# A change to a kernel

A Trainium2 kernel in raw Bass. Each change is traced through the code before it is run; then its result is given, and at the end why.

## The inputs

From the reference program:

~~~python
kernel_name = 'mk_flamingo_gated_d4_seqx_r8_8317c4'
~~~

The reference program's inputs, by name, type and shape:

~~~text
x: float32 [4, 256, 128]
ctx_1024: float32 [4, 256, 128]
mask_1x1xSxS2_ik1: int32 [1, 1, 256, 256]
g_xattn: float32 [4]
g_ffn: float32 [4]
L0_xattn_wq: float32 [128, 128]
L0_xattn_wk: float32 [128, 128]
L0_xattn_wv: float32 [128, 128]
L0_xattn_wo: float32 [128, 128]
L0_ffn_classifier_weight: float32 [40, 128]
L0_ffn_e_score_correction_bias: float32 [40]
L0_ffn_gate_up_proj: float32 [40, 128, 128]
L0_ffn_down_proj: float32 [32, 128, 64]
L1_xattn_Wq: float32 [128, 128]
L1_xattn_bq: float32 [128]
L1_xattn_Wk: float32 [128, 128]
L1_xattn_bk: float32 [128]
L1_xattn_Wv: float32 [128, 128]
L1_xattn_bv: float32 [128]
L1_xattn_Wo: float32 [128, 128]
L1_xattn_bo: float32 [128]
L1_ffn_gate_w: float32 [16, 128]
L1_ffn_w_gate_up: float32 [16, 128, 128]
L1_ffn_w_down: float32 [16, 64, 128]
L1_ffn_shared_w_gate: float32 [352, 128]
L1_ffn_shared_w_up: float32 [352, 128]
L1_ffn_shared_w_down: float32 [128, 352]
L1_ffn_shared_gate_w: float32 [1, 128]
L2_xattn_w_q: float32 [128, 128]
L2_xattn_w_kv: float32 [128, 16]
L2_xattn_w_o: float32 [128, 128]
L2_ffn_ws1: float32 [128, 128]
L2_ffn_bs1: float32 [128]
L2_ffn_ws2: float32 [128, 128]
L2_ffn_bs2: float32 [128]
L2_ffn_We1: float32 [31, 128, 128]
L2_ffn_Be1: float32 [31, 128]
L2_ffn_We2: float32 [31, 128, 128]
L2_ffn_Be2: float32 [31, 128]
L2_ffn_Wr: float32 [128, 31]
L2_ffn_br: float32 [31]
L3_xattn_wq: float32 [128, 128]
L3_xattn_bq: float32 [128]
L3_xattn_wk: float32 [128, 128]
L3_xattn_bk: float32 [128]
L3_xattn_wv: float32 [128, 128]
L3_xattn_bv: float32 [128]
L3_xattn_wo: float32 [128, 128]
L3_xattn_bo: float32 [128]
L3_ffn_Wg: float32 [128, 8]
L3_ffn_W1: float32 [8, 128, 256]
L3_ffn_b1: float32 [8, 256]
L3_ffn_W2: float32 [8, 256, 128]
L3_ffn_b2: float32 [8, 128]
~~~

## The kernel

This version passes the check below. Parts that the changes do not touch are left out, as marked.

~~~python
from contextlib import ExitStack
import numpy as np
import concourse.bass as bass
from concourse import mybir
B, S, D, H, HD = 4, 256, 128, 16, 8
N = B * S
P = 128
NT = N // P
TB = S // P
NHALF, HALF = 2, 512
PARTS = 3
PAIRS = ((0, 0), (0, 1), (1, 0), (1, 1), (0, 2), (2, 0))
QUERY_ORDER = sorted(enumerate(PAIRS), key=lambda pair: pair[1][0])
KROWS = 96
SROWS = KROWS + PARTS
TOPLAGS = 5
BAND = 32
EP = 32
RING = 4
KEPT = 4
NEG = -1.0e30
FLAG = -3.0e38
LN_EPS = 1e-5
MASKED = -10000.0
ROUTE = [dict(E=40, SM=40, K=6, ENT=16), dict(E=17, SM=16, K=2, ENT=11),
         dict(E=31, SM=31, K=3, ENT=32), dict(E=8, SM=8, K=2, ENT=16)]
GLU_COLS, MLP_COLS = 3 * P, 2 * P + 1
R_REAL = 32
SHARED_TILES = 3
SCALE = [None, 1.0 / HD ** 0.5, 1.0, 1.0 / HD ** 0.5]
C_ID, C_DFT, C_INV, C_BLK, C_DPOS, C_IOTA, C_ID3, C_BAND = 0, 128, 640, 1408, 1424, 1425, 1433, 1465
C_ALL = C_BAND + TB * S
def even(L):
    return ROUTE[L]["E"] + ROUTE[L]["E"] % 2
def build(nc, t, out):
    f32, f32r, bf16, i32, u32 = mybir.dt.float32, mybir.dt.float32r, mybir.dt.bfloat16, mybir.dt.int32, mybir.dt.uint32
    ALU, ACT, AX = mybir.AluOpType, mybir.ActivationFunctionType, mybir.AxisListType
    ctx = ExitStack()
    with ctx:
        def sb(name, shape, dt=f32):
            return ctx.enter_context(nc.sbuf_tensor(name, shape, dt))
        def sem(name):
            return ctx.enter_context(nc.semaphore(name))
# ... lines 44 to 50 left out
        ctxT = sb("ctxT", [P, N])
        consts = sb("consts", [P, C_ALL])
        ident = consts[:, C_ID:C_ID + P]
        identb = sb("identb", [P, P], bf16)
        ones_row = sb("ones_row", [1, P])
        ones_col = sb("ones_col", [P, 1])
# ... lines 57 to 69 left out
        wr = [sb(f"wr{L}", [P, even(L)]) for L in range(4)]
        wrpair = [sb(f"wrpair{L}", [P, 2 * even(L)], f32r) for L in range(4)]
        br2 = sb("br2", [P, ROUTE[2]["E"]])
        cbias = sb("cbias", [P, ROUTE[0]["E"]])
        b2 = {L: sb(f"b2_{L}", [PARTS * EP, P]) for L in (2, 3)}
        b2part = {L: sb(f"b2part{L}", [PARTS * EP, PARTS, P], bf16) for L in (2, 3)}
        rmax = sb("rmax", [P, NT])
        rsum = sb("rsum", [P, NT])
        rrec = sb("rrec", [P, NT])
        top8 = sb("top8", [P, NT, 8])
        gzero = sb("gzero", [P, NT])
        zsg = sb("zsg", [P, NT])
        ring = sb("ring", [P, RING, GLU_COLS])
        qf, kf = sb("qf", [P, N]), sb("kf", [P, N])
        qp, kp = sb("qp", [P, PARTS, N], bf16), sb("kp", [P, PARTS, N], bf16)
        qst, kst = sb("qst", [P, H, N], bf16), sb("kst", [P, H, N], bf16)
        vall = sb("vall", [P, NT, H, 32])
        pT = sb("pT", [P, 8, 2 * S])
        negmax = sb("negmax", [P, B, TB, H])
        nmrest = sb("nmrest", [P, TB, 4])
        nmpart = sb("nmpart", [P, 4 * B, TB, PARTS, 4], bf16)
        nmT = sb("nmT", [TB * PARTS * 4, 4 * B, P], bf16)
        oT = sb("oT", [P, 4 * S])
        orec = sb("orec", [P, TB, H])
        ocor = sb("ocor", [P, TB, H, 9])
        ocomb = sb("ocomb", [P, TB, H, 9])
        emask = sb("emask", [P, B, TB, H])
        onrm = xn
        onT = qf
        act_out, hid = pT[:, 0:2, :], pT[:, 2:4, :]
        routing = pT[:, :, :].rearrange("p a n -> p (a n)")
        shifted, probs, flagged, picked = (routing[:, n * NT * 40:(n + 1) * NT * 40].rearrange("p (t e) -> p t e", t=NT)
                                           for n in range(4))
        ranked = shifted
        wtab, wrest = (pT[:, 4, n * NT * EP:(n + 1) * NT * EP].rearrange("p (t e) -> p t e", t=NT) for n in range(2))
        wpart = pT[:, 5, 0:NT * PARTS * EP // 2].bitcast(bf16).rearrange("p (t a e) -> p t a e", t=NT, a=PARTS)
        wT = pT[0:PARTS * EP, 6, :].bitcast(bf16)
        rest = pT[:, 0, :]
        yT = oT
        pick64 = qf[0:PARTS * EP, :].bitcast(bf16)
        mask_i = qp[:, 0:2, :].rearrange("p a n -> p (a n)").bitcast(i32).rearrange("p (a k n) -> p a k n", a=2, k=TB)
        negq = ctx_tok[:, 4:8, :].rearrange("p a n -> p (a n)").bitcast(bf16).rearrange("p (a k n) -> p a k n", a=2, k=TB)
        negk = sb("negk", [P, TB, S], bf16)
        maskedT = ctx_tok[:, 0:4, :].rearrange("p a n -> p (a n)").rearrange("p (k n) -> p k n", k=TB)
        umask = consts[:, C_DFT:C_DFT + B * TB * H * 9].rearrange("p (b q n) -> p b q n", b=B, q=TB)
        negfloor = sb("negfloor", [P, TB])
        dft_in = kf
        kfreq = qf[:, :].rearrange("p (a n) -> p a n", a=2)
        prod = pT[:, 0:5, :]
        b2rest = pT[0:PARTS * EP, 7, 0:P]
        small = pT[:, 5, :]
        corr8 = small[:, 0:32].rearrange("p (b n) -> p b n", b=B)
        lag8 = small[:, 32:64].bitcast(u32).rearrange("p (b n) -> p b n", b=B)
        mix8 = small[:, 64:96].rearrange("p (b n) -> p b n", b=B)
        sel = small[:, 96:256].rearrange("p (i n) -> p i n", n=HD)
        cw = small[:, 256:316].rearrange("p (a n) -> p a n", a=3)
        csum = small[:, 320:328].rearrange("p (a n) -> p a n", a=2)
        roll_i = small[:, 328:368].bitcast(i32).rearrange("p (a n) -> p a n", a=2)
        mixT = pT[:, 6, :].rearrange("p (b n) -> p b n", b=B)
        mixo = pT[:, 7, :]
        vo = oT
        ctx_nat = kp[:, 0:2, :].rearrange("p a n -> p (a n)").bitcast(f32).rearrange("p (t d) -> p t d", t=NT)
        PS = ctx.enter_context(nc.psum_tensor("PS", [P, 8, HALF], f32))
        def banks(a, n=2):
            return PS[:, a:a + n, :].rearrange("p a n -> p (a n)")
        ld_x, ld_ctx, ld_ctxT, ld_const, ld_gate = sem("ld_x"), sem("ld_ctx"), sem("ld_ctxT"), sem("ld_const"), sem("ld_gate")
        ld_att = [sem(f"ld_att{L}") for L in range(4)]
        ld_route = sem("ld_route")
        ld_mask = sem("ld_mask")
        stored = sem("stored")
        set_pool, set_dve, gate_ready = sem("set_pool"), sem("set_dve"), sem("gate_ready")
        dstep, astep = sem("dstep"), sem("astep")
        ln_var, ln_rstd, ln_xn, ln_tr, ln_xhi = sem("ln_var"), sem("ln_rstd"), sem("ln_xn"), sem("ln_tr"), sem("ln_xhi")
        ln_xlo, wq_split = sem("ln_xlo"), sem("wq_split")
        masks_ready, stacks_set, kstep, biased = (sem(n) for n in ("masks_ready", "stacks_set", "kstep", "biased"))
        ac = {n: sem("ac_" + n) for n in ("kin", "kine", "kfreq", "kfe", "qin", "qine", "qfreq", "prod", "corr", "top",
                                          "exp", "mix", "mo", "moe", "z", "ze", "vo", "voe", "out")}
        adds = dict(q=2, k=2, v=1, kf=4, qf=2, kparts=2, qparts=2, vall=2, s=B * H, mx=B * H, nmp=4 * B, nmt=4 * B, nmc=4 * B,
                    st=B * H, p=B * H, pv=4 * B, oe=B, ot=B, on=B, fin_t=2, fin_e=2, fin=2)
        at = {n: sem(f"at_{n}") for n in (*adds, "u", "ue", "em")}
        at_kst = [None] + [[sem(f"at{L}_kst{h}") for h in range(NHALF)] for L in range(1, 4)]
        at_qst = [None] + [[sem(f"at{L}_qst{h}") for h in range(NHALF)] for L in range(1, 4)]
        at_nmd = [sem(f"at_nmd{g}") for g in range(4)]
        rt = {n: sem("rt_" + n) for n in ("logits", "shift", "exp", "parts", "tr", "wT")}
        ring_in = [sem(f"ring_in{k}") for k in range(RING)]
        mo = [{n: sem(f"mo{L}_{n}") for n in ("wstep", "wup", "wdown", "up", "spread", "act", "gated", "hid", "hi", "lo", "y",
                                            "yT", "ytr")} for L in range(4)]
        x_done = sem("x_done")
        block = ctx.enter_context(nc.Block())
        glu_w = {0: t["glu0"], 1: t["glu1"]}
        mlp_w = {2: t["mlp2"], 3: t["mlp3"]}
        before = [[sum(len(range(k, ROUTE[M]["ENT"], RING)) for M in range(L)) for k in range(RING)] for L in range(4)]
        UP_AHEAD = 2
        U_BANK = (0, 1, 4, 5)
        LAG = 12
        NU = B * H
        def groups(entries):
            return (entries - 1) // RING
        @block.sync
        def _(sp):
            sp.dma_start(x[:, :, :], t["x"]).then_inc(ld_x, 16)
            sp.dma_start(consts[:, :], t["consts"]).then_inc(ld_const, 16)
            sp.dma_start(ctx_tok[:, :, :], t["ctx_tok"]).then_inc(ld_ctx, 16)
            sp.dma_start(ctx_nat[:, :, :], t["ctx_nat"]).then_inc(ld_ctx, 16)
# ... lines 174 to 187 left out
            def load_ring(L, w, cols):
                M = mo[L]
# ... lines 190 to 203 left out
            def stack_keys(L):
                if L == 1:
                    sp.wait_ge(stacks_set, 7)
                else:
                    sp.wait_ge(at["p"], (L - 1) * NU)
                for hf in range(NHALF):
                    sp.wait_ge(at["kparts"], (L - 1) * adds["kparts"] + hf + 1)
                    for n, (_, g) in enumerate(PAIRS):
                        sp.dma_start(kst[n * HD:(n + 1) * HD, :, hf * HALF:(hf + 1) * HALF],
                                     kp[:, g, hf * HALF:(hf + 1) * HALF]).then_inc(at_kst[L][hf], 16)
            def attention(L):
# ... lines 215 to 223 left out
                for G in range(4 * B):
                    b, g = divmod(G, 4)
                    sp.wait_ge(A["nmc"], pre["nmc"] + G + 1)
                    for q in range(TB):
                        sp.dma_start(qst[KROWS:SROWS, 4 * g:4 * g + 4, b * S + q * P:b * S + (q + 1) * P],
                                     nmT[q * PARTS * 4:(q + 1) * PARTS * 4, G, :]).then_inc(at_nmd[g], 16)
            load_ring(0, glu_w[0], GLU_COLS)
# ... lines 231 to 244 left out
        def _(pool):
# ... lines 246 to 249 left out
            def stacks(which, n):
                for stack, lo, value in which:
                    pool.wait_ge(stacks_set, n)
                    pool.memset(stack[lo:lo + 32, :, :].bitcast(f32), value).then_inc(stacks_set, 1)
                    n += 1
            def split_weights(L, glu):
                M, n = mo[L], ROUTE[L]["ENT"]
                ups = 2 * P if glu else P
                def split(step, slot, pair, c, ready):
                    w = ring[:, slot, c]
                    ones = ones_col[:, :].broadcast_to([P, c.stop - c.start])
                    pool.tensor_tensor(wpair[:, pair, 0, c], w, ones, ALU.mult).then_inc(M["wstep"], 1)
                    pool.wait_ge(M["wstep"], step)
                    pool.tensor_tensor(wpair[:, pair, 1, c], ring[:, slot, c], wpair[:, pair, 0, c].bitcast(f32),
                                       ALU.subtract).then_inc(ready, 1)
                def hidden_part(e, slot, full, first=False):
                    pool.wait_ge(ring_in[slot], full)
                    if not first:
                        pool.wait_ge(M["up"], 2 * e - 2)
                    split(max(2 * e, 1) if first else 2 * e, slot, slot % 2, slice(0, ups), M["wup"])
                def result_part(e, slot, last, first=False):
                    if not first:
                        pool.wait_ge(M["y"], 2 * e - 2 + UP_AHEAD)
                    split(2 * e + (2 if last else 3), slot, slot % 2, slice(ups, ups + P), M["wdown"])
                hidden_part(0, 0, 16 * (before[L][0] + 1), first=True)
                if L < 3:
                    split_keys(L + 1)
                for e in range(RING):
                    ne = (e + 1) % RING
                    hidden_part(e + 1, ne, 16 * (before[L][ne] + 1 + (e + 1) // RING), first=(e + 1 < 2))
                    result_part(e, e, False, first=(e < 2))
                with pool.Fori(1, groups(n)) as i:
                    for k in range(RING):
# ... lines 283 to 306 left out
            def split_query_weights(L):
                pool.wait_ge(ld_att[L], 32 if L == 2 else 48)
                pool.tensor_copy(wqpair[:, 0, :], att_w[L][:, 0:P]).then_inc(wq_split, 1)
                pool.wait_ge(wq_split, 2 * L - 1)
                pool.tensor_tensor(wqpair[:, 1, :], att_w[L][:, 0:P], wqpair[:, 0, :].bitcast(f32),
                                   ALU.subtract).then_inc(wq_split, 1)
            def layer_norm(s):
                for hf in range(NHALF):
                    pool.wait_ge(ln_var, NHALF * s + hf + 1)
                    c = slice(4 * hf, 4 * hf + 4)
                    pool.tensor_tensor(rstd[:, c], veps[:, c], mhalf[:, c], ALU.pow).then_inc(ln_rstd, 1)
            def output_bias(L):
                if L == 2:
                    return
                n = 0 if L == 1 else 2
                pool.wait_ge(ld_att[L], 48)
                pool.wait_ge(gate_ready, 1)
                pool.wait_ge(ln_rstd, NHALF * (2 * L + 1))
                pool.tensor_scalar(bo[L][:, :], bo[L][:, :], gtan[:, L:L + 1], None, ALU.mult).then_inc(biased, 1)
                pool.wait_ge(biased, n + 1)
                pool.wait_ge(ln_xn, NT * (2 * L + 1))
                pool.tensor_tensor(x[:, :, :], x[:, :, :], bo[L][:, :].unsqueeze(1).broadcast_to([P, NT, D]),
                                   ALU.add).then_inc(biased, 1)
            ones_pair = float(np.array([0x3F803F80], np.uint32).view(np.float32)[0])
            pool.memset(vall[:, :, :, 8:9], 1.0).then_inc(stacks_set, 1)
# ... lines 332 to 347 left out
        def _(pe):
            def layer_norm(s, halves=(0, 1)):
                if s % 2 == 1 and s < 7:
                    pe.wait_ge(at["vall"], (s + 1) // 2 * adds["vall"])
                for hf in halves:
                    pe.wait_ge(ln_xn, NT * s + 4 * hf + 4)
                    for k in range(4):
                        mm = pe.transpose(PS[:, 6 + hf, k * P:(k + 1) * P], xn[:, 4 * hf + k, :], ident)
                    mm.then_inc(ln_tr, 1)
            def autocorrelation():
                W = att_w[0]
                dft = consts[:, C_DFT:C_DFT + 2 * S]
                inv = consts[:, C_INV:C_INV + 3 * S]
                def dft_tokens(src, bank, done):
                    for b in range(B):
                        for k in range(TB):
                            mm = pe.matmul(PS[:, bank + b // 2, (b % 2) * S:(b % 2 + 1) * S], src[:, TB * b + k, :],
                                           dft[:, k * S:(k + 1) * S], start=(k == 0), stop=(k == TB - 1))
                    mm.then_inc(done, 1)
                def project(bank, w, done):
                    for f in range(2):
                        for b in range(B):
                            mm = pe.matmul(PS[:, bank + f, b * P:(b + 1) * P],
                                           dft_in[:, b * S + f * P:b * S + (f + 1) * P], w, start=True, stop=True)
                    mm.then_inc(done, 1)
# ... lines 373 to 408 left out
            def route(L):
                E = even(L)
# ... lines 411 to 414 left out
                for i in range(NT):
# ... lines 416 to 419 left out
                    pe.matmul(o, xhi[:, c], wrpair[L][:, :], start=True, stop=True)
                    mm = pe.matmul(o[:, 0:E], xlo[:, c], wrpair[L][:, 0:E], start=False, stop=True, skip_group_check=True)
                mm.then_inc(rt["logits"], 1)
            def turn_weights(L):
                pe.wait_ge(rt["parts"], L + 1)
                for i in range(NT):
                    mm = pe.transpose(PS[0:PARTS * EP, 1 - i // 4, (i % 4) * 64:(i % 4 + 1) * 64].bitcast(bf16),
                                      wpart[:, i, :, :].rearrange("p a e -> p (a e)"), identb[:, :])
                mm.then_inc(rt["tr"], 1)
                pe.wait_ge(rt["wT"], 2 * (L + 1))
            def experts(L, glu):
                M, n = mo[L], ROUTE[L]["ENT"]
                def product(o, pair, c, hi, lo, start):
                    w_hi, w_lo = wpair[:, pair, 0, c], wpair[:, pair, 1, c]
                    pe.matmul(o, w_hi, hi, start=start, stop=False, skip_group_check=True)
                    pe.matmul(o, w_hi, lo, start=False, stop=False, skip_group_check=True)
                    return pe.matmul(o, w_lo, hi, start=False, stop=start, skip_group_check=True)
                def up(unit, entry, slot, hf):
                    if hf == 0:
                        pe.wait_ge(M["wup"], entry + 1)
                    pe.wait_ge(M["gated"] if glu else M["hid"], unit + 1)
                    c = slice(hf * HALF, (hf + 1) * HALF)
                    mm = product(PS[:, 2 + hf, :], slot % 2, slice(0, P), xhi[:, c], xlo[:, c], True)
                    if glu:
                        mm = product(PS[:, 4 + hf, :], slot % 2, slice(P, 2 * P), xhi[:, c], xlo[:, c], True)
                    mm.then_inc(M["up"], 1)
                def spread(unit, entry, hf):
                    pe.wait_ge(M["hid"], unit + 1)
                    if glu:
                        w = pick64[:, bass.ds(entry * P, P)]
                    else:
                        w = pick[:, bass.ds(entry, 1)].broadcast_to([PARTS * EP, P])
                    pe.matmul(PS[:, 6 + hf, :], w, wT[:, hf * HALF:(hf + 1) * HALF],
                              start=True, stop=True).then_inc(M["spread"], 1)
                def down(unit, entry, kept):
                    slot, hf = kept // 2, kept % 2
                    if hf == 0:
                        pe.wait_ge(M["wdown"], entry + 1)
                    pe.wait_ge(M["lo"], unit + 1)
                    c = slice(2 * P, 3 * P) if glu else slice(P, 2 * P)
                    product(PS[:, hf, :], slot % 2, c, hid_hi[:, kept, :], hid_lo[:, kept, :], False).then_inc(M["y"], 1)
                for hf in range(NHALF):
                    up(hf, 0, 0, hf)
                turn_weights(L)
                for hf in range(NHALF):
                    if glu:
                        mm = pe.matmul(PS[:, hf, :], zerob[:, 0:P], zerob[:, :], start=True, stop=False,
                                       skip_group_check=True)
                    else:
                        for j in range(PARTS):
                            mm = pe.matmul(PS[:, hf, :], b2part[L][:, j, :], wT[:, hf * HALF:(hf + 1) * HALF],
                                           start=(j == 0), stop=False, skip_group_check=True)
                    mm.then_inc(M["y"], 1)
                if glu:
# ... lines 474 to 481 left out
                with pe.Fori(1, groups(n)) as i:
                    for k in range(RING):
                        for hf in range(NHALF):
                            u = 2 * RING * i + 2 * k + hf
                            up(u + 2, RING * i + k + 1, (k + 1) % RING, hf)
                            spread(u + 2, RING * i + k + 1, hf)
                            down(u - 1, RING * i + (k if hf else k - 1), (2 * k + hf - 1) % KEPT)
                for u in range(2 * RING * groups(n), 2 * n + 1):
                    if u + 2 < 2 * n:
# ... lines 491 to 498 left out
            def project_keys(L):
                W, row = att_w[L], att_row[L]
                pe.wait_ge(ld_att[L], 32 if L == 2 else 48)
                for hf in range(NHALF):
                    pe.matmul(PS[:, hf, :], W[:, P:2 * P], ctxT[:, hf * HALF:(hf + 1) * HALF],
                              start=True, stop=True).then_inc(at["k"], 1)
                if L > 1:
                    pe.wait_ge(at["on"], (L - 1) * adds["on"])
                    pe.wait_ge(at["fin_e"], (L - 1) * adds["fin_e"])
                else:
                    pe.wait_ge(ac["voe"], 1)
                for i in range(NT):
                    o = PS[:, 6 + i // 4, (i % 4) * P:(i % 4 + 1) * P]
                    pe.matmul(o, ctxT[:, i * P:(i + 1) * P], W[:, 2 * P:3 * P], start=True, stop=False)
                    mm = pe.matmul(o, ones_row[:, :], row[:, 0:P], start=False, stop=True)
                mm.then_inc(at["v"], 1)
            def attention(L):
                A, W, row = at, att_w[L], att_row[L]
                pre = {n: (L - 1) * k for n, k in adds.items()}
                if L == 3:
                    pe.wait_ge(A["vall"], pre["vall"] + 2)
                    pe.wait_ge(masks_ready, 1)
                    for b in range(B):
                        for q in range(TB):
                            for k in range(TB):
                                mm = pe.matmul(PS[:, U_BANK[b], q * H * 9:(q + 1) * H * 9],
                                               maskedT[:, k, q * P:(q + 1) * P], vall[:, TB * b + k, :, 0:9],
                                               start=(k == 0), stop=(k == TB - 1))
                        mm.then_inc(A["u"], 1)
                for hf in range(NHALF):
                    layer_norm(2 * L, (hf,))
                    pe.wait_ge(ln_xlo, NHALF * (2 * L - 1) + hf + 1)
                    if hf == 0:
                        pe.wait_ge(wq_split, 2 * L)
                    c = slice(hf * HALF, (hf + 1) * HALF)
                    pe.matmul(PS[:, 2 + hf, :], wqpair[:, 0, :], xhi[:, c], start=True, stop=False)
                    pe.matmul(PS[:, 2 + hf, :], wqpair[:, 0, :], xlo[:, c], start=False, stop=False)
                    pe.matmul(PS[:, 2 + hf, :], wqpair[:, 1, :], xhi[:, c], start=False, stop=True).then_inc(A["q"], 1)
                if L == 3:
                    pe.wait_ge(A["ue"], B)
                if L == 2:
                    pe.wait_ge(masks_ready, 1)
                def max_scores(v):
                    b, u = divmod(v, H)
                    h0, q = u // 2 * 2, u % 2
                    if u == 0 and b % 2 == 0:
                        pe.wait_ge(at_kst[L][b // 2], 16 * len(PAIRS))
                        pe.wait_ge(at_qst[L][b // 2], 16 * len(PAIRS))
                    if v >= 2:
                        pe.wait_ge(A["mx"], pre["mx"] + v - 1)
                    if L >= 2:
                        pe.matmul(PS[:, v % 2, :], identb[:, :],
                                  negq[:, L - 2, q:q + 1, :].broadcast_to([P, 2, S]), start=True, stop=False,
                                  skip_group_check=True)
                    for j in range(2):
                        mm = pe.matmul(PS[:, v % 2, j * S:(j + 1) * S],
                                       qst[0:KROWS, h0 + j, b * S + q * P:b * S + (q + 1) * P],
                                       kst[0:KROWS, h0 + j, b * S:(b + 1) * S], start=(L == 1), stop=True,
                                       skip_group_check=True)
                    mm.then_inc(A["s"], 1)
                def turn_max(G):
                    pe.wait_ge(A["nmp"], pre["nmp"] + G + 1)
                    if G >= 1:
                        pe.wait_ge(A["nmc"], pre["nmc"] + G)
                    if 4 * G >= H + LAG + 2:
                        pe.wait_ge(A["on"], pre["on"] + (4 * G - H - LAG - 2) // H + 1)
                    pe.transpose(PS[0:TB * PARTS * 4, 6, 0:64].bitcast(bf16),
                                 nmpart[:, G, :, :, :].rearrange("p q a n -> p (q a n)"), identb[:, :]).then_inc(A["nmt"], 1)
                def shifted_scores(w):
                    b, h = divmod(w, H)
                    if h % 4 == 0:
                        pe.wait_ge(at_nmd[h // 4], 16 * TB * (B * (L - 1) + b + 1))
                    if w == 0:
                        pe.wait_ge(A["qparts"], pre["qparts"] + 2)
                    if w >= 2:
                        pe.wait_ge(A["p"], pre["p"] + w - 1)
                    if L >= 2:
                        neg = (negq[:, 0, :, :] if L == 2 else negk[:, :, :]).rearrange("p k n -> p (k n)")
                        pe.matmul(PS[:, 2 + w % 2, :], identb[:, :], neg, start=True, stop=False,
                                  skip_group_check=True)
                    for k in range(TB):
                        mm = pe.matmul(PS[:, 2 + w % 2, k * S:(k + 1) * S],
                                       kst[0:SROWS, h, b * S + k * P:b * S + (k + 1) * P],
                                       qst[0:SROWS, h, b * S:(b + 1) * S], start=(L == 1), stop=True,
                                       skip_group_check=True)
                    mm.then_inc(A["st"], 1)
                def weigh_values(b, g):
                    pe.wait_ge(A["p"], pre["p"] + H * b + 4 * g + 4)
                    if g == 0:
                        if b > 0:
                            pe.wait_ge(A["oe"], pre["oe"] + b)
                        else:
                            pe.wait_ge(A["vall"], pre["vall"] + 2)
                    for k in range(TB):
                        for j in range(4):
                            h = 4 * g + j
                            mm = pe.matmul(PS[32 * j:32 * j + 32, 4 + g // 2, (g % 2) * S:(g % 2 + 1) * S],
                                           vall[:, TB * b + k, h, :], pT[:, (H * b + h) % 8, k * S:(k + 1) * S],
                                           start=(k == 0), stop=(k == TB - 1), skip_group_check=True)
                    mm.then_inc(A["pv"], 1)
                def turn_outputs(b):
                    pe.wait_ge(A["oe"], pre["oe"] + b + 1)
                    pe.wait_ge(A["nmc"], pre["nmc"] + min(4 * b + 8, 4 * B))
                    if b >= 1:
                        pe.wait_ge(A["on"], pre["on"] + b)
                    for q in range(TB):
                        for g in range(4):
                            mm = pe.transpose(PS[:, 6 + q, g * P:(g + 1) * P],
                                              oT[:, g * S + q * P:g * S + (q + 1) * P], ident)
                    mm.then_inc(A["ot"], 1)
                def turn_normalised(hf):
                    pe.wait_ge(A["on"], pre["on"] + 2 * hf + 2)
                    if hf == 0:
                        pe.wait_ge(A["mx"], pre["mx"] + NU)
                    for k in range(4):
                        mm = pe.transpose(PS[:, 0, k * P:(k + 1) * P], onrm[:, 4 * hf + k, :], ident)
                    mm.then_inc(A["fin_t"], 1)
                def project_outputs(hf):
                    pe.wait_ge(A["fin_e"], pre["fin_e"] + hf + 1)
                    if hf == 1:
                        pe.wait_ge(A["p"], pre["p"] + NU)
                    for k in range(4):
                        i = 4 * hf + k
                        mm = pe.matmul(PS[:, 1 + hf, k * P:(k + 1) * P], onT[:, i * P:(i + 1) * P],
                                       W[:, 3 * P:4 * P], start=True, stop=True)
                    mm.then_inc(A["fin"], 1)
# ... lines 625 to 659 left out
        def _(act):
            def layer_norm(s, halves=(0, 1)):
                for hf in halves:
                    act.wait_ge(ln_tr, NHALF * (s - 1) + hf + 1)
                    c = slice(hf * HALF, (hf + 1) * HALF)
                    act.activation(xhi[:, c], PS[:, 6 + hf, :], ACT.Copy).then_inc(ln_xhi, 1)
# ... lines 666 to 682 left out
            def route(L):
                SM = ROUTE[L]["SM"]
                act.wait_ge(rt["shift"], L + 1)
                act.activation(probs[:, :, 0:SM], shifted[:, :, 0:SM], ACT.Exp).then_inc(rt["exp"], 1)
                if L == 1:
                    act.activation(zsg[:, :], shifted[:, :, 16], ACT.Exp, scale=-1.0).then_inc(rt["exp"], 1)
                if L < 2:
                    act.activation(pick64.rearrange("k (e f) -> k e f", e=EP),
                                   pick[:, :].unsqueeze(2).broadcast_to([PARTS * EP, EP, P // 2]), ACT.Copy).then_inc(astep, 1)
                func = ACT.Silu if L < 2 else (ACT.Gelu if L == 2 else ACT.Relu)
                act.activation(warm[:, :], gates[:, 0:1], func).then_inc(astep, 1)
            def take_weights(L):
                act.wait_ge(rt["tr"], L + 1)
                act.activation(wT[:, 0:HALF], PS[0:PARTS * EP, 1, 0:S].bitcast(bf16), ACT.Copy).then_inc(rt["wT"], 1)
            def experts(L, glu):
                M, n = mo[L], ROUTE[L]["ENT"]
                func = ACT.Silu if glu else (ACT.Gelu if L == 2 else ACT.Relu)
                def unit(u, slot, hf):
                    act.wait_ge(M["up"], u + 1)
                    act.wait_ge(M["gated"] if glu else M["hid"], u + 1)
                    bias = 0.0 if glu else ring[:, slot, 2 * P:2 * P + 1]
                    act.activation(act_out[:, hf, :], PS[:, 2 + hf, :], func, bias=bias).then_inc(M["act"], 1)
                def first_part(u, kept, first=False):
                    hf = kept % 2
                    act.wait_ge(M["hid"], u + 1 + UP_AHEAD)
                    if not first:
                        act.wait_ge(M["y"], u + 1 + UP_AHEAD - KEPT)
                    act.activation(hid_hi[:, kept, :], hid[:, hf, :], ACT.Copy).then_inc(M["hi"], 1)
# ... lines 711 to 740 left out
                def copy_max(G):
                    b, g = divmod(G, 4)
                    act.wait_ge(A["nmt"], pre["nmt"] + G + 1)
                    act.activation(nmT[:, G, :], PS[0:TB * PARTS * 4, 6, 0:64].bitcast(bf16), ACT.Copy).then_inc(A["nmc"], 1)
                    if L == 3 and g == 3:
                        act.activation(emask[:, b, :, :], emask[:, b, :, :], ACT.Exp, scale=sc).then_inc(A["em"], 1)
                def take_outputs(b):
                    act.wait_ge(A["pv"], pre["pv"] + 4 * (b + 1))
                    if b >= 1:
                        act.wait_ge(A["ot"], pre["ot"] + b)
                    act.activation(oT[:, :], banks(4), ACT.Copy).then_inc(A["oe"], 1)
# ... lines 752 to 800 left out
        def _(dve):
            steps = [0]
            def link(ins):
                steps[0] += 1
                ins.then_inc(dstep, 1)
                dve.wait_ge(dstep, steps[0])
            def run(instructions):
                for n, ins in enumerate(instructions):
                    steps[0] += 1
                    ins.then_inc(dstep, 1)
                dve.wait_ge(dstep, steps[0])
            def ln_statistics(s, hf):
                tiles = range(4 * hf, 4 * hf + 4)
                run(dve.bn_stats(stats[:, i, :], x[:, i, :]) for i in tiles)
                run(dve.bn_aggr(mv[:, i, :], stats[:, i, :]) for i in tiles)
                c = slice(4 * hf, 4 * hf + 4)
                dve.tensor_scalar(veps[:, c], mv[:, c, 1], LN_EPS, None, ALU.add).then_inc(ln_var, 1)
            def ln_apply(s, hf):
                dve.wait_ge(ln_rstd, NHALF * s + hf + 1)
                for i in range(4 * hf, 4 * hf + 4):
                    dve.tensor_scalar(xn[:, i, :], x[:, i, :], mv[:, i, 0:1], rstd[:, i:i + 1],
                                      ALU.subtract, ALU.mult).then_inc(ln_xn, 1)
            def ln_turned(s, halves=(0, 1)):
                for hf in halves if s > 0 else ():
                    dve.wait_ge(ln_xhi, NHALF * (s - 1) + hf + 1)
                    c = slice(hf * HALF, (hf + 1) * HALF)
                    dve.tensor_tensor(xlo[:, c], PS[:, 6 + hf, :], xhi[:, c].bitcast(f32), ALU.subtract).then_inc(ln_xlo, 1)
            def layer_norm(s, add=None):
                for hf in range(NHALF):
                    if add:
# ... lines 831 to 843 left out
            def add_half(hf, bank, g, ready, count):
                dve.wait_ge(ready, count)
                xs = x[:, 4 * hf:4 * hf + 4, :].rearrange("p a n -> p (a n)")
                if g is None:
                    link(dve.tensor_tensor(xs, PS[:, bank, :], xs, ALU.add))
                else:
                    link(dve.scalar_tensor_tensor(out=xs, in0=PS[:, bank, :], scalar=gtan[:, g:g + 1], in1=xs,
                                                  op0=ALU.mult, op1=ALU.add))
            def prepare_routing():
                dve.wait_ge(ld_route, 16 * 8)
                E = [even(L) for L in range(4)]
                run(dve.tensor_copy(wrpair[L][:, 0:E[L]], wr[L][:, :]) for L in range(4))
                run(dve.tensor_tensor(wrpair[L][:, E[L]:2 * E[L]], wr[L][:, :], wrpair[L][:, 0:E[L]].bitcast(f32),
                                      ALU.subtract) for L in range(4))
                for L in (2, 3):
                    link(dve.tensor_copy(b2part[L][:, 0, :], b2[L][:, :]))
                    link(dve.tensor_tensor(b2rest[:, :], b2[L][:, :], b2part[L][:, 0, :], ALU.subtract))
                    link(dve.tensor_copy(b2part[L][:, 1, :], b2rest[:, :]))
                    link(dve.tensor_tensor(b2part[L][:, 2, :], b2rest[:, :], b2part[L][:, 1, :], ALU.subtract))
            def autocorrelation():
# ... lines 864 to 881 left out
                w0, w1, w2 = (cw[:, j, :].rearrange("p (b i) -> p b i", b=B) for j in range(3))
                dve.tensor_tensor(w0, top, corr8[:, :, 0:1].broadcast_to([P, B, TOPLAGS]), ALU.subtract).then_inc(ac["top"], 1)
                link(dve.tensor_scalar(roll_i[:, 0, :].rearrange("p (b i) -> p b i", b=B), lag8[:, :, 0:TOPLAGS], -1.0,
                                       consts[:, C_DPOS:C_DPOS + 1], ALU.mult, ALU.add))
# ... lines 886 to 902 left out
            def route(L):
                r = ROUTE[L]
                E, SM, K = r["E"], r["SM"], r["K"]
# ... lines 906 to 911 left out
                link(dve.tensor_copy(raw, lg[:, :, :, even(L):even(L) + E]))
                link(dve.tensor_tensor(raw, lg[:, :, :, 0:E], raw, ALU.add))
                if L == 2:
                    link(dve.tensor_tensor(shifted[:, :, 0:E], shifted[:, :, 0:E],
                                           br2[:, :].unsqueeze(1).broadcast_to([P, NT, E]), ALU.add))
                link(dve.tensor_reduce(rmax[:, :], shifted[:, :, 0:SM], AX.X, ALU.max))
                dve.tensor_tensor(shifted[:, :, 0:SM], shifted[:, :, 0:SM],
                                  rmax[:, :].unsqueeze(2).broadcast_to([P, NT, SM]), ALU.subtract).then_inc(rt["shift"], 1)
                dve.wait_ge(rt["exp"], L + 1 + (L >= 1))
                link(dve.tensor_reduce(rsum[:, :], probs[:, :, 0:SM], AX.X, ALU.add))
                link(dve.reciprocal(rrec[:, :], rsum[:, :]))
                link(dve.tensor_tensor(probs[:, :, 0:SM], probs[:, :, 0:SM],
                                       rrec[:, :].unsqueeze(2).broadcast_to([P, NT, SM]), ALU.mult))
                ranking = probs
                if L == 0:
                    ranking = ranked
                    link(dve.tensor_tensor(ranked[:, :, 0:SM], probs[:, :, 0:SM],
                                           cbias[:, :].unsqueeze(1).broadcast_to([P, NT, SM]), ALU.add))
                run(dve.max(top8[:, i, :], ranking[:, i, 0:SM]) for i in range(NT))
                link(dve.memset(top8[:, :, K:8], FLAG))
                run(dve.match_replace(out=flagged[:, i, 0:SM], in_to_replace=top8[:, i, :],
# ... lines 933 to 935 left out
                if L == 0:
                    link(dve.tensor_scalar(wtab[:, :, :], picked[:, :, 0:R_REAL], 2.5, None, ALU.mult))
                    link(dve.tensor_reduce(rsum[:, :], picked[:, :, R_REAL:SM], AX.X, ALU.add))
                    link(dve.tensor_scalar(gzero[:, :], rsum[:, :], 2.5, gtan[:, 4:5], ALU.mult, ALU.mult))
                elif L == 1:
                    link(dve.memset(wtab[:, :, SM + 2 * SHARED_TILES:EP], 0.0))
                    link(dve.tensor_reduce(rsum[:, :], picked[:, :, 0:SM], AX.X, ALU.add))
                    link(dve.reciprocal(rrec[:, :], rsum[:, :]))
                    link(dve.tensor_tensor(wtab[:, :, 0:SM], picked[:, :, 0:SM],
                                           rrec[:, :].unsqueeze(2).broadcast_to([P, NT, SM]), ALU.mult))
                    link(dve.tensor_scalar(rsum[:, :], zsg[:, :], 1.0, None, ALU.add))
                    link(dve.reciprocal(rrec[:, :], rsum[:, :]))
                    link(dve.tensor_copy(wtab[:, :, SM:SM + 2 * SHARED_TILES],
                                         rrec[:, :].unsqueeze(2).broadcast_to([P, NT, 2 * SHARED_TILES])))
                elif L == 2:
                    link(dve.tensor_copy(wtab[:, :, 0:SM], picked[:, :, 0:SM]))
                    link(dve.memset(wtab[:, :, SM:EP], 1.0))
                else:
                    link(dve.memset(wtab[:, :, 2 * SM:EP], 0.0))
                    for i in range(2):
# ... lines 956 to 962 left out
            def experts(L, glu):
# ... lines 964 to 966 left out
                if L == 0:
                    run(dve.scalar_tensor_tensor(out=x[:, i, :], in0=xn[:, i, :], scalar=gzero[:, i:i + 1],
                                                 in1=x[:, i, :], op0=ALU.mult, op1=ALU.add) for i in range(NT))
                if L == 2:
                    link(dve.scalar_tensor_tensor(out=x[:, :, :], in0=xn[:, :, :], scalar=gtan[:, 4 + L:5 + L],
                                                  in1=x[:, :, :], op0=ALU.mult, op1=ALU.add))
                def unit(u, kept, hf_first=False, first=False):
                    hf = kept % 2
                    dve.wait_ge(M["act"], u + 1)
# ... lines 976 to 989 left out
                def second_part(u, kept):
                    dve.wait_ge(M["hi"], u + 1)
                    dve.tensor_tensor(hid_lo[:, kept, :], hid[:, kept % 2, :], hid_hi[:, kept, :].bitcast(f32),
                                      ALU.subtract).then_inc(M["lo"], 1)
# ... lines 994 to 1004 left out
                if L == 3:
                    for hf in range(NHALF):
                        dve.wait_ge(M["ytr"], hf + 1)
                        xs = x[:, 4 * hf:4 * hf + 4, :].rearrange("p a n -> p (a n)")
                        dve.tensor_tensor(xs, PS[:, 2 + hf, :], xs, ALU.add).then_inc(x_done, 1)
            def prepare_masks():
                dve.wait_ge(ld_const, 16)
                dve.wait_ge(ld_mask, 32)
                link(dve.tensor_copy(negq[:, 0, :, :].rearrange("p k n -> p (k n)"), consts[:, C_BAND:C_BAND + TB * S]))
                link(dve.tensor_scalar(negq[:, 1, :, :], mask_i[:, 0, :, :], 0.0, NEG, ALU.is_equal, ALU.mult))
                link(dve.tensor_scalar(negk[:, :, :], mask_i[:, 1, :, :], 0.0, NEG, ALU.is_equal, ALU.mult))
                link(dve.tensor_scalar(maskedT[:, :, :], mask_i[:, 1, :, :], 0.0, None, ALU.is_equal))
                link(dve.tensor_scalar(maskq_f, mask_i[:, 0, :, :], 0.0, None, ALU.is_equal))
                link(dve.tensor_reduce(negfloor[:, :], maskq_f, AX.X, ALU.max))
                dve.tensor_scalar(negfloor[:, :], negfloor[:, :], -3.0e37, 3.0e37, ALU.mult, ALU.add).then_inc(dstep, 1)
                steps[0] += 1
                dve.wait_ge(dstep, steps[0])
                dve.tensor_scalar(negfloor[:, :], negfloor[:, :], -MASKED / SCALE[3], None, ALU.max).then_inc(masks_ready, 1)
            maskq_f = pT[:, 7, 0:TB * S].rearrange("p (k n) -> p k n", k=TB)
            def attention(L):
                A, pre = at, {n: (L - 1) * k for n, k in adds.items()}
                for hf in range(NHALF):
                    if hf == 1:
                        ln_turned(2 * L, (1,))
                    c, done = slice(hf * HALF, (hf + 1) * HALF), A["qparts"]
                    dve.wait_ge(A["qf"], pre["qf"] + hf + 1)
                    link(dve.scalar_tensor_tensor(out=rest[:, :], in0=PS[:, 2 + hf, :], scalar=att_w[L][:, 4 * P:4 * P + 1],
                                                  in1=qp[:, 0, c], op0=ALU.add, op1=ALU.subtract))
                    link(dve.tensor_copy(qp[:, 1, c], rest[:, :]))
                    dve.tensor_tensor(qp[:, 2, c], rest[:, :], qp[:, 1, c], ALU.subtract).then_inc(done, 1)
                    dve.wait_ge(done, pre["qparts"] + hf + 1)
                def split_max(b, g):
                    c = slice(4 * g, 4 * g + 4)
                    nm, part = negmax[:, b, :, c], nmpart[:, 4 * b + g, :, :, :]
                    if L == 3:
                        for q in range(TB):
                            link(dve.tensor_scalar(negmax[:, b, q, c], negmax[:, b, q, c], negfloor[:, q:q + 1], None,
                                                   ALU.min))
                        link(dve.tensor_scalar(emask[:, b, :, c], nm, MASKED / SCALE[3], 0.0, ALU.add, ALU.min))
                    link(dve.tensor_copy(part[:, :, 0, :], nm))
                    link(dve.tensor_tensor(nmrest[:, :, :], nm, part[:, :, 0, :], ALU.subtract))
                    link(dve.tensor_copy(part[:, :, 1, :], nmrest[:, :, :]))
                    dve.tensor_tensor(part[:, :, 2, :], nmrest[:, :, :], part[:, :, 1, :], ALU.subtract).then_inc(A["nmp"], 1)
                def normalise(b):
                    dve.wait_ge(A["ot"], pre["ot"] + b + 1)
                    o = PS[:, 6:8, :].rearrange("p q (h c) -> p q h c", h=H)[:, :, :, 0:9]
                    if L == 3:
                        dve.wait_ge(A["em"], b + 1)
                        for q in range(TB):
                            link(dve.tensor_tensor(ocor[:, q, :, :],
                                                   umask[:, b, q, :].rearrange("p (h c) -> p h c", h=H),
                                                   emask[:, b, q, :].unsqueeze(2).broadcast_to([P, H, 9]), ALU.mult))
                        link(dve.tensor_tensor(ocomb[:, :, :, :], o, ocor[:, :, :, :], ALU.add))
                        o = ocomb[:, :, :, :]
                    link(dve.reciprocal(orec[:, :, :], o[:, :, :, 8]))
                    for q in range(TB):
                        ins = dve.tensor_tensor(onrm[:, TB * b + q, :].rearrange("p (h d) -> p h d", h=H),
                                                o[:, q, :, 0:HD], orec[:, q, :].unsqueeze(2).broadcast_to([P, H, HD]),
                                                ALU.mult)
                        if q < TB - 1:
                            link(ins)
                    ins.then_inc(A["on"], 1)
                done_norm = 0
                for v in range(NU):
                    b, u = divmod(v, H)
                    h0, q = u // 2 * 2, u % 2
                    dve.wait_ge(A["s"], pre["s"] + v + 1)
                    dve.tensor_reduce(negmax[:, b, q, h0:h0 + 2], PS[:, v % 2, :].rearrange("p (h k) -> p h k", h=2),
                                      AX.X, ALU.max, negate=True).then_inc(A["mx"], 1)
                    if u % 4 == 3:
                        dve.wait_ge(A["mx"], pre["mx"] + v + 1)
                        split_max(b, u // 4)
                    if v >= LAG + H + 8 and (v - LAG) % H == 8:
                        normalise(done_norm)
                        done_norm += 1
                if L != 2:
                    dve.wait_ge(biased, 2 if L == 1 else 4)
                add_half(0, 1, L, A["fin"], pre["fin"] + 1)
                ln_statistics(2 * L + 1, 0)
                ln_apply(2 * L + 1, 0)
                for b in range(done_norm, B):
                    normalise(b)
                add_half(1, 2, L, A["fin"], pre["fin"] + 2)
                ln_statistics(2 * L + 1, 1)
                ln_apply(2 * L + 1, 1)
                ln_turned(2 * L + 1)
            dve.wait_ge(ld_const, 16)
            dve.tensor_copy(identb[:, :], ident).then_inc(set_dve, 1)
            id3 = consts[0:PARTS * EP, C_ID3:C_ID3 + EP]
            dve.tensor_copy(pick[:, :], id3).then_inc(set_dve, 1)
            dve.wait_ge(ld_x, 16)
            autocorrelation()
            layer_norm(1, lambda hf: add_half(hf, 4 + hf, 0, ac["out"], 1))
            route(0)
            experts(0, True)
            for L in range(1, 4):
                layer_norm(2 * L, lambda hf: add_half(hf, 2 + hf, None, mo[L - 1]["ytr"], hf + 1))
                attention(L)
                route(L)
                experts(L, L < 2)
def constants():
    c = np.zeros((P, C_ALL), np.float32)
    c[:, C_ID:C_ID + P] = np.eye(P)
    time, freq = np.arange(S), np.arange(P)
    angle = 2 * np.pi * np.outer(time, freq) / S
    nyq = (-1.0) ** time
    fwd = np.concatenate([np.cos(angle), np.sin(angle)], 1)
    fwd[:, P] = nyq
    c[:, C_DFT:C_DFT + 2 * S] = fwd.reshape(P, TB, 2 * P).reshape(P, -1)
    two = np.where(freq == 0, 1.0, 2.0)[:, None] / S
    icos, isin = two * np.cos(angle.T), two * np.sin(angle.T)
    icos2 = icos.copy()
    icos2[0] = nyq / S
    c[:, C_INV:C_INV + 3 * S] = np.concatenate([icos, icos2, isin], 1)
    c[:, C_BLK:C_BLK + H] = np.tile(np.eye(H), (HD, 1))
    c[:, C_DPOS] = np.arange(P) // H + S
    c[:, C_IOTA:C_IOTA + HD] = np.arange(HD)
    c[:PARTS * EP, C_ID3:C_ID3 + EP] = np.tile(np.eye(EP), (PARTS, 1))
    band = np.where(np.abs(np.subtract.outer(time, time)) <= BAND, 0.0, NEG)
    c[:, C_BAND:] = interleave(band)
    return c
def interleave(m):
    m = m.reshape(P, TB, P, TB)
    return m.transpose(0, 1, 3, 2).reshape(P, TB * S)
def tokens_on_partitions(a):
    return a.reshape(B, P, TB, D).transpose(1, 0, 2, 3).reshape(P, NT, D)
def arrays(i):
# ... lines 1132 to 1136 left out
    a = {"x": tokens_on_partitions(i["x"]), "ctx_tok": tokens_on_partitions(i["ctx_1024"]),
         "ctx_nat": i["ctx_1024"].reshape(NT, P, D).transpose(1, 0, 2),
         "ctxT": tokens_on_partitions(i["ctx_1024"]).transpose(2, 1, 0).reshape(D, N), "consts": constants(),
         "gates": np.concatenate([i["g_xattn"], i["g_ffn"]])}
    a["att_w0"] = np.concatenate([i["L0_xattn_wq"][:, heads_minor], i["L0_xattn_wk"][:, heads_minor], i["L0_xattn_wv"], i["L0_xattn_wo"], zero, zero], 1)
    wkv = i["L2_xattn_w_kv"]
    att = {1: (i["L1_xattn_Wq"].T, i["L1_xattn_Wk"].T, i["L1_xattn_Wv"].T, i["L1_xattn_Wo"].T, i["L1_xattn_bq"],
               i["L1_xattn_bk"], i["L1_xattn_bv"], i["L1_xattn_bo"]),
           2: (i["L2_xattn_w_q"], np.tile(wkv[:, :HD], (1, H)), np.tile(wkv[:, HD:], (1, H)), i["L2_xattn_w_o"],
# ... lines 1146 to 1148 left out
    for L, (wq, wk, wv, wo, bq, bk, bv, bo) in att.items():
# ... lines 1150 to 1157 left out
    for L in range(4):
# ... lines 1159 to 1161 left out
    def glu(gate, up, down):
        pair = lambda w: w.reshape(-1, P, D)
        return np.concatenate([pair(gate).transpose(0, 2, 1), pair(up).transpose(0, 2, 1), pair(down)], 2)
# ... lines 1165 to 1179 left out
    a["b2_3"] = np.tile(b23, (PARTS, 1))
# ... lines 1181 to 1184 left out
def kernel(**inputs):
    import concourse.bacc as bacc
    from concourse.bass_utils import run_bass_kernel_spmd
    nc = bacc.Bacc("TRN2", target_bir_lowering=False, num_devices=1)
    data = arrays(inputs)
    t = {k: nc.dram_tensor(f"in_{k}", v.shape, mybir.dt.from_np(v.dtype), kind="ExternalInput").ap()
         for k, v in data.items()}
    out = nc.dram_tensor("out_x", (P, NT, D), mybir.dt.float32, kind="ExternalOutput").ap()
    build(nc, t, out)
    r = run_bass_kernel_spmd(nc, [{f"in_{k}": v for k, v in data.items()}], core_ids=[0])
    got = np.asarray(r.results[0]["out_x"])
    return got.reshape(P, B, TB, D).transpose(1, 0, 2, 3).reshape(B, S, D)
~~~

## The check

Each version is built for the chip and then run in the instruction-level simulator with its race detector on. The run must end, and the outputs must be finite and agree with the reference within bounds. A version can fail by a data race, a semaphore race, a deadlock, NaN or inf, wrong values, a read of memory that it has not written, or a refusal by the build. The simulator fills memory that was never written with NaN and refuses most reads of bytes that still belong to an earlier tile.

## Change 1, to the kernel above

~~~diff
--- before.py
+++ after.py
@@ -112,6 +112,7 @@
         negk = sb("negk", [P, TB, S], bf16)
         maskedT = ctx_tok[:, 0:4, :].rearrange("p a n -> p (a n)").rearrange("p (k n) -> p k n", k=TB)
         umask = consts[:, C_DFT:C_DFT + B * TB * H * 9].rearrange("p (b q n) -> p b q n", b=B, q=TB)
+        masked = consts[:, C_BAND:C_BAND + TB * S].bitcast(bf16).rearrange("p (j n) -> p j n", j=4)
         negfloor = sb("negfloor", [P, TB])
         dft_in = kf
         kfreq = qf[:, :].rearrange("p (a n) -> p a n", a=2)
@@ -546,15 +547,10 @@
                         pe.wait_ge(at_qst[L][b // 2], 16 * len(PAIRS))
                     if v >= 2:
                         pe.wait_ge(A["mx"], pre["mx"] + v - 1)
-                    if L >= 2:
-                        pe.matmul(PS[:, v % 2, :], identb[:, :],
-                                  negq[:, L - 2, q:q + 1, :].broadcast_to([P, 2, S]), start=True, stop=False,
-                                  skip_group_check=True)
                     for j in range(2):
                         mm = pe.matmul(PS[:, v % 2, j * S:(j + 1) * S],
                                        qst[0:KROWS, h0 + j, b * S + q * P:b * S + (q + 1) * P],
-                                       kst[0:KROWS, h0 + j, b * S:(b + 1) * S], start=(L == 1), stop=True,
-                                       skip_group_check=True)
+                                       kst[0:KROWS, h0 + j, b * S:(b + 1) * S], start=True, stop=True)
                     mm.then_inc(A["s"], 1)
                 def turn_max(G):
                     pe.wait_ge(A["nmp"], pre["nmp"] + G + 1)
@@ -1069,8 +1065,17 @@
                     b, u = divmod(v, H)
                     h0, q = u // 2 * 2, u % 2
                     dve.wait_ge(A["s"], pre["s"] + v + 1)
-                    dve.tensor_reduce(negmax[:, b, q, h0:h0 + 2], PS[:, v % 2, :].rearrange("p (h k) -> p h k", h=2),
-                                      AX.X, ALU.max, negate=True).then_inc(A["mx"], 1)
+                    if L == 1:
+                        dve.tensor_reduce(negmax[:, b, q, h0:h0 + 2], PS[:, v % 2, :].rearrange("p (h k) -> p h k", h=2),
+                                          AX.X, ALU.max, negate=True).then_inc(A["mx"], 1)
+                    else:
+                        if v >= 2:
+                            dve.wait_ge(A["mx"], pre["mx"] + v - 1)
+                        for j in range(2):
+                            ins = dve.tensor_tensor_reduce(masked[:, v % 2 * 2 + j, :], PS[:, v % 2, j * S:(j + 1) * S],
+                                                           negq[:, L - 2, q, :], -1.0, 3.4e38, ALU.add, ALU.min,
+                                                           negmax[:, b, q, h0 + j:h0 + j + 1])
+                        ins.then_inc(A["mx"], 1)
                     if u % 4 == 3:
                         dve.wait_ge(A["mx"], pre["mx"] + v + 1)
                         split_max(b, u // 4)
~~~

### Trace

1. Hunks in order.
 - Hunk 1 adds `masked`, a bf16 view of `consts[:, C_BAND:C_BAND + TB * S]`, shaped [P, 4, 256].
 - Hunk 2, in PE `max_scores`, removes the identity matmul that put `negq` into bank `v % 2` for L >= 2. Both score matmuls become `start=True, stop=True` without `skip_group_check`.
 - Hunk 3, in the DVE loop of `attention`, keeps `tensor_reduce` for L == 1. For L = 2 and 3 it issues two `tensor_tensor_reduce`, one per head j. Each reads half of a bank and `negq[:, L - 2, q, :]`, and writes `masked[:, v % 2 * 2 + j, :]` and one column of `negmax`. Only the second increments `mx`. A DVE wait on `mx` is added for v >= 2.

2. Shape and extent of `masked`. C_BAND = 1465 and TB*S = 512 fp32 columns, so 1024 bf16 elements, or 4 slots of 256. The view starts at byte 5860, a multiple of 4 and of 2. `umask` starts at column 128 and takes 4*2*16*9 = 1152 columns, ending at 1280. `id3` covers 1433 to 1464. Neither touches column 1465. No SBUF is added.

3. Does anything still need the band constants? The printed reader is `link(dve.tensor_copy(negq[:, 0, :, :]..., consts[:, C_BAND:C_BAND + TB * S]))` in `prepare_masks`. Its `link` waits for completion on the DVE itself. Its call site is left out. PE still executes `if L == 2: pe.wait_ge(masks_ready, 1)` ahead of the layer-2 scores, and the DVE needs `s` from those scores before the first new write. The only printed increment of `masks_ready` is the last instruction of `prepare_masks`, so the band read precedes v = 0 of layer 2. The consts load precedes it through `ld_const`.

4. Is `negq` written and ordered for the DVE read? Both planes are written by linked DVE instructions before `masks_ready`. Layer 2 uses plane 0, layer 3 plane 1. The removed matmul read the same planes at the same place, with `q:q + 1` broadcast over two heads; each head now takes `negq[:, L - 2, q, :]`, shape [P, 256]. The output and the PSUM slice are also [P, 256]. Partition p is query p of tile q in both forms, because the removed left operand was the identity.

5. PE flags. For a given v, j = 0 writes columns 0 to 255 of the bank and j = 1 writes 256 to 511. The second start clears the bank's written-bits, not its data; the Trainium skill's PSUM page says this. Head 0 is one finished matmul that nothing adds to, so its values survive. Could the dropped `skip_group_check` meet a group left open by `experts`, whose `product` on banks 0 and 1 never stops? `project_keys` already starts and stops full-width matmuls in banks 0 and 1 without that flag, after the previous layer's experts. In layer 3 the `u` matmuls also close with `stop=(k == TB - 1)`. No open group remains in the printed lines.

6. Arithmetic. The operands read as scale -1.0, initial 3.4e38, op0 add, op1 min, accumulator output. Thus each stream element is -(s + neg), and the minimum is -max(s + neg), what `tensor_reduce(..., negate=True)` gave. An unmasked row with max 5 gives -5 both ways. A masked key gives about 1e30, finite in bf16. 3.4e38 is below the fp32 maximum. A fully masked row in layer 3 gives 1e30, and `split_max` still takes the minimum with `negfloor`. If the accumulated value were rounded through bf16, the softmax shift would move slightly and the normalisation would cancel it, the layer-3 correction using the same `negmax`.

7. Operand rules. `in0` is the only PSUM tensor input; `in1` is SBUF, so the rule of one PSUM tensor for VectorE is kept. One SBUF tensor input cannot form the two-quadrant hang pair. The main output goes to SBUF as bf16 and the accumulator column is fp32, so the reduction result is not low-precision. The exact positional signature is not printed; the order scale, scalar, op0, op1, accumulator fits the types passed.

8. `masked` reuse by hand. v = 0 writes slots 0 and 1, v = 1 writes 2 and 3, v = 2 writes 0 and 1 again. At v = 2 the wait is `pre + 1`, met only once v = 0 has incremented. At v = 30 it is `pre + 29`, met by v = 28. At v = 63 it is `pre + 62`, met by v = 61. For layer 3, v = 0: layer 2 ended at v = 63, where u = 15 and 15 % 4 == 3, so the DVE waited for all 64. The order across layers holds.

9. Is j = 0 covered, since only j = 1 carries `.then_inc(A["mx"], 1)`? Several consumers rely on it, among them PE refilling bank v % 2 after `mx >= pre + v - 1`, `split_max` reading `negmax`, and the slot reuse. The two instructions write different slots and different `negmax` columns, so neither depends on the other. The skill's VectorE page says the next op does not start until the pipe empties, and calls that no visibility fence for an unwaited reader; another page gives VectorE a strict FIFO queue. Here readers do wait, on the increment of the later instruction. A FIFO, one-pipe engine finishes j = 0 before j = 1's completion, accumulator read included. Other DVE code increments on every instruction (`run`, `link`), so how the detector credits an unmarked predecessor remains the residual doubt; PE already uses one increment after several instructions, though that is another engine.

10. Bank conflicts. While the DVE reads bank v % 2, PE may write the other bank for v + 1. PE returns to the same bank for v + 2 only after `mx >= pre + v + 1`. That increment now follows the reads of both halves. Between j = 0 and j = 1 of one v the PE has no permission to write the bank.

11. Semaphore counts. `mx` still gets one increment per v, 64 per layer, matching `adds["mx"] = B * H`. `turn_normalised` waits for `pre["mx"] + NU`, still exact. `s` is also one per v. The added DVE wait looks two steps back at increments already issued on its own queue, so it cannot block for ever.

12. Weighing. No fault is established. The riskiest new access is the unmarked j = 0 instruction's PSUM read and `negmax` write, closed by the VectorE's in-order queue together with `ins.then_inc(A["mx"], 1)` on its successor. The smaller risks are the builder's handling of `tensor_tensor_reduce` and the detector's view of that pair. The forecast is a pass.

Verdict before the run: it passes the check (chance of passing: 66 in 100).

### Result

The version passed the check.

## Why change 1 passed

A near version failed with a data race:

~~~text
RaceCondition: Single-core race (core 0)
WRITE(consts) without proper synchronization with prior op WRITE(consts) which is DVE instruction #596, but this WRITE is only synchronized with DVE instructions through #595.
Prior Instruction I-7758 : DVE TENSOR_TENSOR_REDUCE_ADD_MIN wait:S[at_s]>=65 out=[dt.bfloat16@consts_set+2930:[[3954, 128], [1, 256]], dt.float32@negmax_set:[[128, 128], [1, 1]]] in=[dt.float32@PS_set:[[4096, 128], [1, 256]], dt.bfloat16@ctx_tok_set+1024:[[2048, 128], [1, 256]], 340000000000000000000000000000000000000, -1] isa_opcode=174 verify=True op_name=TENSOR_TENSOR_REDUCE_ADD_MIN rd1_en=True subdim=0 shape=CustomDveShape.TTSS imm2=0.0 row=1 perf_max=0 stateful=False 
[cut]
~~~

From that version to this one:

~~~diff
--- before.py
+++ after.py
@@ -113,5 +113,5 @@
         maskedT = ctx_tok[:, 0:4, :].rearrange("p a n -> p (a n)").rearrange("p (k n) -> p k n", k=TB)
         umask = consts[:, C_DFT:C_DFT + B * TB * H * 9].rearrange("p (b q n) -> p b q n", b=B, q=TB)
-        masked = consts[:, C_BAND:C_BAND + S].bitcast(bf16).rearrange("p (j n) -> p j n", j=2)
+        masked = consts[:, C_BAND:C_BAND + TB * S].bitcast(bf16).rearrange("p (j n) -> p j n", j=4)
         negfloor = sb("negfloor", [P, TB])
         dft_in = kf
@@ -1070,6 +1070,8 @@
                                           AX.X, ALU.max, negate=True).then_inc(A["mx"], 1)
                     else:
+                        if v >= 2:
+                            dve.wait_ge(A["mx"], pre["mx"] + v - 1)
                         for j in range(2):
-                            ins = dve.tensor_tensor_reduce(masked[:, j, :], PS[:, v % 2, j * S:(j + 1) * S],
+                            ins = dve.tensor_tensor_reduce(masked[:, v % 2 * 2 + j, :], PS[:, v % 2, j * S:(j + 1) * S],
                                                            negq[:, L - 2, q, :], -1.0, 3.4e38, ALU.add, ALU.min,
                                                            negmax[:, b, q, h0 + j:h0 + j + 1])
~~~

The weakest place is the scratch output `masked`, which nothing in the printed code reads but which is rewritten for every v. For one v, j = 0 and j = 1 write different slots. With `masked[:, v % 2 * 2 + j, :]` a slot returns two trips later, behind `dve.wait_ge(A["mx"], pre["mx"] + v - 1)`. At v = 2 that asks for pre + 1, which the increment after v = 0's second reduce gives.

The near version had two slots, `masked[:, j, :]`, and no such wait. Its message names the earlier write: I-7758 waits for `S[at_s]>=65`, which is 64 + 1, so layer 2, v = 0; it writes bf16 offset 2930 = 2 × 1465, slot 0. The later write is not printed; it is likely v = 1, j = 0, which wrote the same slot without waiting on `mx`. The detector saw it ordered only through DVE #595, while the prior write is #596.

The rule comes from the message: two DVE writes of the same bytes need a wait or an explicit drain between them, program order alone not being credited. The four slots keep v = 1 off v = 0's bytes. At v = 2 an order also runs through PE, which waits for `mx` at pre + 1 before the scores whose `s` the DVE awaits, so four slots without the added wait might also pass (not run). The removed mask matmul leaves a complete `start=True, stop=True` product per half bank, and `mx` still rises once per v.

On a chip. No chip run of this version is shown, and a pass in the simulator leaves that open.

The trace in hindsight. The forecast was right. Step 8 decides it: slot reuse at v = 2 waits for pre + 1, from v = 0. Step 5 is false in saying `project_keys` runs in banks 0 and 1 "after the previous layer's experts": PE `layer_norm(s)` for odd s below 7 waits for `at["vall"]` of layer (s + 1) // 2, so the keys and values of layer 2 are projected before layer norm 3, ahead of layer 1's experts. Its "No open group remains in the printed lines" also rested on left-out lines of `experts`. The run settles that the simulator accepts the starts without `skip_group_check`, that the operand order of `tensor_tensor_reduce` is right, and that the detector credits the unmarked j = 0 through j = 1's increment, the doubt of step 9.

To carry over. When a fused VectorE reduce gains a throwaway output, check reuse of that scratch as well: each rewrite needs a wait on a semaphore covering the earlier write, or an explicit drain between the two, even on the same engine and even if nobody reads it.
